# A change to a kernel

A Trainium2 kernel in raw Bass for eight cores. Each change is traced through the code before it is run; then its result is given, and at the end why.

## The inputs

From the reference program:

~~~python
kernel_name = 'mk_sandwich_d1_jaxref_1024_d296aa'
def setup_inputs(seed: int = 0):
    np.random.seed(seed)
    _w = jnp.asarray
    def _L0_attn_setup():
        import jax, jax.numpy as jnp
        import numpy as np
        D = 1024
        H = 16
        S = 2048
        B = 2
        LN_EPS = 1e-05
        key = jax.random.key(seed)
        ks = jax.random.split(key, 8)
        x = jax.random.normal(ks[0], (B, S, D), dtype=jnp.float32)
        W_w = jax.random.normal(ks[1], (3 * D, D), dtype=jnp.float32) * 0.02
        W_b = jnp.zeros((3 * D,), dtype=jnp.float32)
        proj_w = jax.random.normal(ks[2], (D, D), dtype=jnp.float32) * 0.02
        proj_b = jnp.zeros((D,), dtype=jnp.float32)
        ln_g = jnp.ones((D,), dtype=jnp.float32)
        ln_b = jnp.zeros((D,), dtype=jnp.float32)
        rpb = jax.random.normal(ks[3], (2 * S - 1, H), dtype=jnp.float32)
        return {'x': x, 'W_w': W_w, 'W_b': W_b, 'proj_w': proj_w, 'proj_b': proj_b, 'ln_g': ln_g, 'ln_b': ln_b, 'rpb': rpb}
    _L0_attn_in = _L0_attn_setup()
    def _L0_ffn_setup():
        import jax, jax.numpy as jnp
        import numpy as np
        HIDDEN = 1024
        INNER = 4096
        def _weight_quant(w):
            scale = 1.0 / jnp.clip(jnp.mean(jnp.abs(w)), 1e-05)
            wq = jnp.clip(jnp.round(w * scale), -1.0, 1.0) / scale
            return w + jax.lax.stop_gradient(wq - w)
        def _act_quant(x):
            scale = 127.0 / jnp.clip(jnp.max(jnp.abs(x), axis=-1, keepdims=True), 1e-05)
            xq = jnp.clip(jnp.round(x * scale), -128.0, 127.0) / scale
            return x + jax.lax.stop_gradient(xq - x)
        def _bitlinear(x, w):
            return jnp.einsum('bsi,oi->bso', _act_quant(x), _weight_quant(w))
        key = jax.random.key(seed)
        k0, k1, k2, k3 = jax.random.split(key, 4)
        x = jax.random.normal(k0, (4, 2048, HIDDEN), dtype=jnp.float32)
        w_gate = jax.random.normal(k1, (INNER, HIDDEN), dtype=jnp.float32) / np.sqrt(HIDDEN)
        w_up = jax.random.normal(k2, (INNER, HIDDEN), dtype=jnp.float32) / np.sqrt(HIDDEN)
        w_down = jax.random.normal(k3, (HIDDEN, INNER), dtype=jnp.float32) / np.sqrt(INNER)
        return {'x': x, 'w_gate': w_gate, 'w_up': w_up, 'w_down': w_down}
    _L0_ffn_in = _L0_ffn_setup()
    _d = {
        "L0_attn_x": _L0_attn_in["x"],
        "L0_attn_W_w": _L0_attn_in["W_w"],
        "L0_attn_W_b": _L0_attn_in["W_b"],
        "L0_attn_proj_w": _L0_attn_in["proj_w"],
        "L0_attn_proj_b": _L0_attn_in["proj_b"],
        "L0_attn_ln_g": _L0_attn_in["ln_g"],
        "L0_attn_ln_b": _L0_attn_in["ln_b"],
        "L0_attn_rpb": _L0_attn_in["rpb"],
        "L0_ffn_w_gate": _L0_ffn_in["w_gate"],
        "L0_ffn_w_up": _L0_ffn_in["w_up"],
        "L0_ffn_w_down": _L0_ffn_in["w_down"],
    }
    _x0 = _d["L0_attn_x"]
    _d["L0_attn_x"] = jax.random.normal(jax.random.fold_in(jax.random.key(seed), 1), (8, 2048, 1024), dtype=_x0.dtype)
    del _x0
    return _d
~~~

## The kernel

This version passes the check below. Parts that the changes do not touch are left out, as marked.

~~~python
import numpy as np
from contextlib import ExitStack
import concourse.bass as bass
import concourse.mybir as mybir
from concourse.ap import AP
from concourse.bass_utils import run_bass_kernel_spmd
from concourse.alu_op_type import AluOpType
F32 = mybir.dt.float32
BF16 = mybir.dt.bfloat16
F8 = mybir.dt.float8e4
I32 = mybir.dt.int32
AF = mybir.ActivationFunctionType
AX = mybir.AxisListType
OP = AluOpType
D = 1024
H = 16
INNER = 4096
S = 2048
NT = S // 128
# ... lines 20 to 25 stand in the diff
LAG = 2
def first_of_quarter(gg):
    return GROUPS[gg][2] == 0
# ... lines 29 to 32 left out
def end_of_quarter(q):
    return PER_PAIR * (q // 4) + (4, 12, 24, 40)[q % 4]
def columns(gg):
    _, qd, kt = GROUPS[gg]
    j = max(0, kt - 4 * qd)
    return 512 - 128 * j, 128 * j
# ... lines 39 to 44 stand in the diff
        order += [("q", 0, f), ("k", 0, f)]
# ... lines 46 to 56 stand in the diff
    return max(SMALL.index(("q", hp, qd)), SMALL.index(("k", hp, qd))) + 1
class Own:
    def __init__(self, sem):
        self.sem = sem
        self.n = 0
    def inc(self, ins):
        self.n += 1
        ins.then_inc(self.sem, 1)
    def wait(self, E):
        E.wait_ge(self.sem, self.n)
def build():
    nc = bass.Bass("TRN2", target_bir_lowering=False)
    def din(name, shape):
        return nc.dram_tensor(name, shape, F32, kind="ExternalInput").ap()
    x_in = din("x", [S, D])
# ... lines 72 to 76 left out
    projb_row = din("projb_row", [1, D])
    lng_row = din("lng_row", [1, D])
    lnb_row = din("lnb_row", [1, D])
    rpbmt = din("rpbmt", [H * R])
    wgT = din("wgT", [D, INNER])
    wuT = din("wuT", [D, INNER])
    wdT = din("wdT", [INNER, D])
    id_in = din("id_in", [128, 128])
    j_in = din("j_in", [128, 64])
# ... lines 86 to 93 stand in the diff
        def sem(nm):
            return st.enter_context(nc.semaphore(nm))
        def sems(nm, n):
            return [sem(nm + str(i)) for i in range(n)]
        v_own, a_own, p_own = sem("v_own"), sem("a_own"), sem("p_own")
        l_const, l_id, l_j, v_set, l_bv, l_rpb = (sem("l_const"), sem("l_id"), sem("l_j"), sem("v_set"), sem("l_bv"),
                                                  sem("l_rpb"))
        l_x, v_mvx, p_rsx, v_xn = sems("l_x", 4), sem("v_mvx"), sem("p_rsx"), sem("v_xn")
        t_xtr, a_xtr, l_wv, t_v, v_v = sem("t_xtr"), sem("a_xtr"), sem("l_wv"), sem("t_v"), sem("v_v")
        l_wqk, t_sm, a_sm = sems("l_wqk", 2), sem("t_sm"), sem("a_sm")
# ... lines 104 to 113 stand in the diff
                                                sem("a_xi"), sem("v_xq"))
        l_xt, l_gt = sem("l_xt"), sems("l_gt", 4)
        t_gu, a_silu, v_prod, v_sg, a_gi, v_gq = (sem("t_gu"), sem("a_silu"), sem("v_prod"), sem("v_sg"),
                                                  sem("a_gi"), sem("v_gq"))
        v_mvo, p_rso, a_o, p_fin, s_out = sem("v_mvo"), sem("p_rso"), sem("a_o"), sem("p_fin"), sem("s_out")
        place, offset = {}, {}
        def region(start, parts):
            for nm, shape, dt, size in parts:
                n = size * int(np.prod(shape[1:]))
                start = (start + 31) // 32 * 32
                place[nm] = nc.alloc_sbuf_tensor_at(nm, shape, dt, offset=start)
                offset[nm] = start
                start += n
# ... lines 127 to 133 stand in the diff
            ("mv1", [128, 2], F32, 4), ("rs1", [128, 1], F32, 4), ("mv2", [128, 2], F32, 4), ("rs2", [128, 1], F32, 4),
            ("mv3", [128, 2], F32, 4), ("rs3", [128, 1], F32, 4), ("c2", [128, NT], F32, 4), ("sx", [128, NT], F32, 4),
            ("rsg", [128, NT], F32, 4), ("rsu", [128, NT], F32, 4), ("mx", [128, 2, 4], F32, 4), ("mg", [128, 2], F32, 4),
            ("sg", [128, NT], F32, 4), ("rsd", [128, NT], F32, 4), ("mvo", [128, 2], F32, 4), ("rso", [128, 1], F32, 4),
            ("bo", [128, 1], F32, 4), ("to", [128, 1], F32, 4)])
# ... lines 139 to 162 stand in the diff
            "mv1", "rs1", "mv2", "rs2", "mv3", "rs3", "c2", "sx", "rsg", "rsu"))
        (mx, mg, sg, rsd, mvo, rso, bo, to) = (place[n] for n in ("mx", "mg", "sg", "rsd", "mvo", "rso", "bo", "to"))
        (oT, wproj_bf, wg_sb, x_sb, wv_bf, xn_fm, wu_sb, v_sb, k_sb, w2) = (place[n] for n in (
            "oT", "wproj_bf", "wg_sb", "x_sb", "wv_bf", "xn_fm", "wu_sb", "v_sb", "k_sb", "w2"))
        (p_sb, wqk_bf, osb, rec, chunk, c1, stage, xn_bf, bv_bc) = (place[n] for n in (
# ... lines 168 to 174 stand in the diff
            ps_v = [psum(m, f"ps_v{i}", [128, D]) for i in range(2)]
            ps_tr = [psum(m, f"ps_tr{i}", [128, D], BF16) for i in range(2)]
            ps_sm = [psum(m, f"ps_sm{i}", [128, 512]) for i in range(2)]
        with ExitStack() as m:
            ps_s = [psum(m, f"ps_s{i}", [128, 2, 512]) for i in range(2)]
            ps_o = psum(m, "ps_o", [128, 512])
            ps_den = psum(m, "ps_den", [128, 512])
        with ExitStack() as m:
# ... lines 183 to 190 stand in the diff
            return u - 128
        def row_block(mat, i):
            if mat == 2:
                return i * 128 * D, D
            return (i // 4) * 128 * INNER + (i % 4) * 1024, INNER
        def sync_program(E):
            for t in range(4):
                E.dma_start(out=x_sb[:, t, :], in_=x_in[t * 128:(t + 1) * 128, :]).then_inc(l_x[t], 16)
            E.dma_start(out=wb_sb[:], in_=wb_pc).then_inc(l_const, 16)
            E.dma_start(out=mask_sb[:], in_=mask_in).then_inc(l_const, 16)
            E.dma_start(out=bv_bc[:], in_=AP(wbv_row.tensor, 0, [[0, 128], [1, D]])).then_inc(l_bv, 16)
# ... lines 202 to 211 stand in the diff
                load_block(t - 4)
            def store_block(u):
                _, mat, i = unit(u)
# ... lines 215 to 253 stand in the diff
                E.dma_start(out=wd_sb[:, pi % 4, :, :],
                            in_=AP(wd_dram.tensor, (pi % 8) * 512 * D, [[D, 128], [128 * D, 4], [1, D]])
                            ).then_inc(l_wd[pi % 4], 16)
            def load_x(t):
                if t < NT:
                    E.wait_ge(v_x1, t)
                    E.dma_start(out=xr[:], in_=x_in[t * 128:(t + 1) * 128, :]).then_inc(l_xr, 16)
            def store_out(t):
                E.wait_ge(p_fin, t + 1)
                E.dma_start(out=out[t * 128:(t + 1) * 128, :], in_=ob[:]).then_inc(s_out, 16)
            def transpose_xq(t):
                E.wait_ge(v_xq, t + 1)
                if t >= 2:
                    E.wait_ge(t_gu, 8 * (t - 1))
                E.dma_start(out=xq_fm[:, t % 2, :, :], in_=xq_tm[:], transpose=True).then_inc(l_xt, 16)
            def transpose_gu(t, j):
                E.wait_ge(v_gq, 4 * t + j + 1)
# ... lines 271 to 280 stand in the diff
                transpose_gu(t - 1, 0)
                transpose_gu(t - 1, 1)
                if t >= 2:
# ... lines 284 to 296 left out
        def gpsimd_program(E):
# ... lines 298 to 306 left out
            def mask_bias(hp):
# ... lines 308 to 310 left out
                E.tensor_tensor(w2[:, hp % 2, 0:128], w2[:, hp % 2, 0:128], mask_sb[:], OP.add).then_inc(p_w2, 1)
            E.dma_start(out=id_bf[:], in_=id_in).then_inc(l_id, 16)
# ... lines 313 to 315 left out
            E.dma_start(out=j_bf[:], in_=j_in).then_inc(l_j, 16)
# ... lines 317 to 319 left out
            for t in range(NT):
                E.wait_ge(v_mvx, t + 1)
                own.inc(E.tensor_scalar(rsx[:, t:t + 1], mvx[:, t, 1:2], 1e-5, None, OP.add))
                own.wait(E)
                own.inc(E.tensor_tensor(rsx[:, t:t + 1], rsx[:, t:t + 1], neghalf[:], OP.pow))
                own.wait(E)
                own.inc(E.tensor_scalar(nbx[:, t:t + 1], mvx[:, t, 0:1], -1.0, None, OP.mult))
                own.wait(E)
                E.tensor_tensor(nbx[:, t:t + 1], nbx[:, t:t + 1], rsx[:, t:t + 1], OP.mult).then_inc(p_rsx, 1)
            def normalize(quarter):
                hp, qd = divmod(quarter, 4)
# ... lines 331 to 336 stand in the diff
            mask_bias(0)
            mask_bias(1)
            E.wait_ge(t_sm, small_done(0, 3))
            load_qk(2)
# ... lines 341 to 346 stand in the diff
                if hp + 2 < NP:
                    E.wait_ge(t_s, PER_PAIR * (hp + 1))
                    load_bias(hp + 2)
# ... lines 350 to 360 stand in the diff
                own.wait(E)
                own.inc(E.tensor_tensor(to[:], to[:], rsd[:, t:t + 1], OP.mult))
                own.wait(E)
                own.inc(E.tensor_scalar(to[:], to[:], 1e-5, None, OP.add))
                own.wait(E)
                own.inc(E.tensor_tensor(to[:], to[:], neghalf[:], OP.pow))
                own.wait(E)
                own.inc(E.tensor_tensor(rso[:], to[:], rsd[:, t:t + 1], OP.mult))
                own.wait(E)
                own.inc(E.tensor_tensor(to[:], mvo[:, 0:1], rso[:], OP.mult))
                own.wait(E)
                E.tensor_tensor(bo[:], c2[:, t:t + 1], to[:], OP.subtract).then_inc(p_rso, 1)
            def add_residual(t):
                E.wait_ge(a_o, t + 1)
# ... lines 375 to 385 stand in the diff
                if t + 1 < NT:
                    rstd(t + 1, mv1, rs1, v_mv1, p_rs1)
                    rstd(t + 1, mv2, rs2, v_mv2, p_rs2)
                    rstd(t + 1, mv3, rs3, v_mv3, p_rs3)
                    add_bias(t + 2)
        def tensor_program(E):
            E.wait_ge(l_id, 16)
            E.wait_ge(v_set, 1)
            def transpose_x(t):
                E.wait_ge(v_xn, t + 1)
                if t >= 2:
                    E.wait_ge(a_xtr, t - 1)
                for c in range(8):
                    mm = E.transpose(ps_tr[t % 2][:, c * 128:(c + 1) * 128], xn_bf[:, t % 2, c * 128:(c + 1) * 128], id_bf[:])
                mm.then_inc(t_xtr, 1)
            def values(t):
# ... lines 402 to 406 left out
                for kc in range(8):
                    for fh in range(2):
                        mm = E.matmul(ps_v[t % 2][:, fh * 512:(fh + 1) * 512], xn_fm[:, kc, t * 128:(t + 1) * 128],
                                      wv_bf[:, kc, fh * 512:(fh + 1) * 512], start=(kc == 0), stop=(kc == 7))
                mm.then_inc(t_v, 1)
            def small(n):
# ... lines 413 to 418 stand in the diff
                for kc in range(8):
                    mm = E.matmul(ps_sm[n % 2][:], wqk_bf[:, a % 2, "qk".index(kind), kc, :],
                                  xn_fm[:, kc, f * 512:(f + 1) * 512], start=(kc == 0), stop=(kc == 7))
                mm.then_inc(t_sm, 1)
# ... lines 423 to 433 left out
            def scores(gg):
                hp, qd, kt = GROUPS[gg]
# ... lines 436 to 442 left out
                if first_of_quarter(gg):
                    E.wait_ge(a_sm, small_done(hp, qd))
# ... lines 445 to 451 left out
                for s in range(2):
                    for c in range(2):
                        mm = E.matmul(ps_s[gg % 2][64 * c:64 * c + 64, s, 0:n], j_bf[64 * s:64 * s + 64, :],
                                      w2[64 * s:64 * s + 64, hp % 2, b0 + 64 - 64 * c:b0 + 64 - 64 * c + n],
                                      start=False, stop=True)
                mm.then_inc(t_s, 1)
            def weigh_values(gg):
                hp, qd, kt = GROUPS[gg]
# ... lines 460 to 462 left out
                if kt == 0:
                    if quarter == 0:
                        E.wait_ge(a_xtr, NT)
                    else:
                        E.wait_ge(a_ln, quarter)
                        E.wait_ge(a_osb, quarter)
                first, last = kt == 0, kt == 4 * qd + 3
                for s in range(2):
                    E.matmul(ps_o[64 * s:64 * s + 64, j:512], v_sb[:, kt, hp * 128 + 64 * s:hp * 128 + 64 * s + 64],
                             p_sb[:, gg % 3, s, 0:n], start=first, stop=last)
                for s in range(2):
# ... lines 474 to 479 stand in the diff
                    scores(gg)
# ... lines 481 to 495 stand in the diff
                    E.wait_ge(l_xt, 16 * (t + 1))
                if i >= 2:
                    E.wait_ge(a_silu, i - 1)
# ... lines 499 to 502 left out
                for kc in range(8):
                    mm = E.matmul(ps_u[k % 2][:], xq_fm[:, t % 2, kc, :], wu_sb[:, kc, k * 512:(k + 1) * 512],
                                  start=(kc == 0), stop=(kc == 7))
                mm.then_inc(t_gu, 1)
            def down(t, i):
# ... lines 508 to 512 left out
                for kc in range(4 * i, 4 * i + 4):
                    for fh in range(2):
                        mm = E.matmul(ps_dn[:, fh * 512:(fh + 1) * 512], gq_fm[:, kc, :],
# ... lines 516 to 542 stand in the diff
                E.bn_stats(st6[:, t % 2, 0:6], x_sb[:, t % 4, 0:512])
                own.inc(E.bn_stats(st6[:, t % 2, 6:12], x_sb[:, t % 4, 512:1024]))
                own.wait(E)
                E.bn_aggr(mvx[:, t, :], st6[:, t % 2, :]).then_inc(v_mvx, 1)
            def norm_x(t):
# ... lines 548 to 550 left out
                E.tensor_scalar(xn_bf[:, t % 2, :], x_sb[:, t % 4, :], mvx[:, t, 0:1], rsx[:, t:t + 1],
                                OP.subtract, OP.mult).then_inc(v_xn, 1)
            def keep_values(t):
                E.wait_ge(t_v, t + 1)
                if t == 0:
# ... lines 556 to 573 stand in the diff
                    E.tensor_reduce(wsum[:, mat:mat + 1], wacc[:, mat, :], AX.X, OP.add).then_inc(v_wsum, 1)
            def below(u):
                _, mat, i = unit(u)
# ... lines 577 to 598 stand in the diff
                    sum_block(u)
                    return
                below(u)
# ... lines 602 to 606 left out
            for t in range(NT):
# ... lines 608 to 610 left out
                if t == 0:
                    E.wait_ge(l_const, 32)
                    E.tensor_scalar(wbq_sb[:], wb_sb[:, 0:8], 1.0 / 32.0, None, OP.mult).then_inc(v_set, 1)
# ... lines 614 to 618 left out
                keep_values(t)
            for u in range(U_EARLY, NU):
                weight_unit(u)
# ... lines 622 to 630 stand in the diff
                own.wait(E)
                E.bn_aggr(mv[:], st6[:, 0, :]).then_inc(done, 1)
            def stats_y(t):
                E.wait_ge(v_y, 2 * t + 2)
                row_stats(yb, mv1, v_mv1)
            def norm_y(t):
                E.wait_ge(p_rs1, t + 1)
                own.inc(E.scalar_tensor_tensor(yb[:], yb[:], mv1[:, 0:1], g_bc[:], OP.subtract, OP.mult))
                own.wait(E)
                own.inc(E.scalar_tensor_tensor(yb[:], yb[:], rs1[:], b_bc[:], OP.mult, OP.add))
                own.wait(E)
# ... lines 642 to 648 stand in the diff
                E.scalar_tensor_tensor(x1b[:, t % 3, :], yb[:], rs2[:], xr[:], OP.mult, OP.add).then_inc(v_x1, 1)
                E.wait_ge(v_x1, t + 1)
                row_stats(x1b[:, t % 3, :], mv3, v_mv3)
            def scale_x1(t):
                s1 = sx[:, t:t + 1]
                E.wait_ge(p_rs3, t + 1)
                own.inc(E.tensor_scalar(yb[:], x1b[:, t % 3, :], mv3[:, 0:1], rs3[:], OP.subtract, OP.mult))
                own.wait(E)
                own.inc(E.reduce_max(s1, yb[:], axis=AX.X, apply_absolute_value=True))
                own.wait(E)
                own.inc(E.tensor_scalar(s1, s1, 1e-5, None, OP.max))
                own.wait(E)
                E.scalar_tensor_tensor(rsg[:, t:t + 1], s1, 1.0 / 127.0, mw[:, 0:1], OP.mult, OP.mult)
                own.inc(E.scalar_tensor_tensor(rsu[:, t:t + 1], s1, 1.0 / 127.0, mw[:, 1:2], OP.mult, OP.mult))
                own.wait(E)
                own.inc(E.reciprocal(s1, s1))
# ... lines 665 to 673 stand in the diff
                if t and k % 2 == 0:
                    E.wait_ge(v_gq, 4 * (t - 1) + k // 2 + 1)
                E.tensor_tensor(gu[:, k * 512:(k + 1) * 512], g_act[:, k % 2, :], ps_u[k % 2][:], OP.mult).then_inc(v_prod, 1)
# ... lines 677 to 681 left out
            def scale_gu(t):
                own.wait(E)
                own.inc(E.reduce_max(mg[:, 0:1], mx[:, t % 2, :], axis=AX.X))
                own.wait(E)
                own.inc(E.tensor_scalar(mg[:, 1:2], mg[:, 0:1], rsu[:, t:t + 1], 1e-5, OP.mult, OP.max))
                own.wait(E)
                E.scalar_tensor_tensor(rsd[:, t:t + 1], mg[:, 1:2], 1.0 / 127.0, mw[:, 2:3], OP.mult, OP.mult)
                own.inc(E.reciprocal(mg[:, 0:1], mg[:, 1:2]))
                own.wait(E)
                E.scalar_tensor_tensor(sg[:, t:t + 1], mg[:, 0:1], 127.0, rsu[:, t:t + 1], OP.mult, OP.mult).then_inc(v_sg, 1)
            def round_gu(t, j):
# ... lines 693 to 697 left out
                E.tensor_copy(gq_tm[:, j % 2, :], gu_i[:, j * 1024:(j + 1) * 1024]).then_inc(v_gq, 1)
            def stats_out(t):
                E.wait_ge(t_wd, 8 * t + 8)
# ... lines 701 to 714 stand in the diff
                    product(t, 0)
                if t >= 2:
# ... lines 717 to 755 left out
        def scalar_program(E):
            own = Own(a_own)
            def keep_small(n):
                kind, a, f = SMALL[n]
                E.wait_ge(t_sm, n + 1)
                cols = slice(f * 512, (f + 1) * 512)
# ... lines 762 to 767 stand in the diff
                    E.activation(k_sb[:, a % 2, cols], ps_sm[n % 2][:], AF.Identity, bias=wb_sb[:, 8 + a:9 + a], scale=1.0
                                 ).then_inc(a_sm, 1)
            for t in range(NT):
                E.wait_ge(t_xtr, t + 1)
                E.activation(xn_fm[:, :, t * 128:(t + 1) * 128], ps_tr[t % 2][:].rearrange("p (a b) -> p a b", a=8),
                             AF.Identity, scale=1.0).then_inc(a_xtr, 1)
# ... lines 774 to 780 left out
            def exp_scores(gg):
                n, _ = columns(gg)
                E.wait_ge(t_s, gg + 1)
                if gg >= 3:
                    E.wait_ge(t_pv, gg - 2)
                E.activation(p_sb[:, gg % 3, :, 0:n], ps_s[gg % 2][:, :, 0:n], AF.Exp, scale=1.0).then_inc(a_exp, 1)
            def take_output(quarter):
                E.wait_ge(t_pv, end_of_quarter(quarter))
                if quarter:
                    E.wait_ge(p_o, quarter)
                E.activation(rec[:], ps_den[:], AF.Ln, scale=1.0).then_inc(a_ln, 1)
# ... lines 792 to 810 stand in the diff
                E.activation(yb_i[:], yb[:], AF.Identity, scale=sx[:, t:t + 1]).then_inc(a_xi, 1)
            def silu(t, k):
# ... lines 813 to 816 left out
                E.activation(g_act[:, k % 2, :], ps_g[k % 2][:], AF.Silu, scale=rsg[:, t:t + 1]).then_inc(a_silu, 1)
            def integers_gu(t, j):
                if j == 0:
                    E.wait_ge(v_sg, t + 1)
                cols = slice(j * 1024, (j + 1) * 1024)
                E.activation(gu_i[:, cols], gu[:, cols], AF.Identity, scale=sg[:, t:t + 1]).then_inc(a_gi, 1)
            def scale_out(t):
                E.wait_ge(p_rso, t + 1)
# ... lines 825 to 833 stand in the diff
                if t >= 2:
                    scale_out(t - 2)
# ... lines 836 to 909 left out
~~~

## The check

Each version is built for the chip and then run in the instruction-level simulator with its race detector on. The run must end, and the outputs must be finite and agree with the reference within bounds. A version can fail by a data race, a semaphore race, a deadlock, NaN or inf, wrong values, a read of memory that it has not written, or a refusal by the build. The simulator fills memory that was never written with NaN and refuses most reads of bytes that still belong to an earlier tile.

## Change 1, to the kernel above

~~~diff
--- before.py
+++ after.py
@@ -20,6 +20,7 @@
 NP = H // 2
 R = 2 * S - 1
 NEG = -1.0e30
+MAGIC = 12582912.0
 GROUPS = [(hp, qd, kt) for hp in range(NP) for qd in range(4) for kt in range(4 * qd + 4)]
 NG = len(GROUPS)
 PER_PAIR = NG // NP
@@ -39,6 +40,20 @@
 UNITS = [("sum", 0), ("sum", 1), ("sum", 2), ("quant", 0), ("quant", 1), ("quant", 2)]
 NU = 32 * len(UNITS)
 U_EARLY = 10
+def block_slots():
+    order = list(range(4, 12)) + list(range(4))
+    slots = [u % 4 if u < 14 or u >= 96 else order[(u - 14) % 12] for u in range(NU)]
+    before, turn, last, count = [], [], {}, {}
+    for u, k in enumerate(slots):
+        before.append(last.get(k))
+        count[k] = count.get(k, 0) + 1
+        turn.append(count[k])
+        last[k] = u
+    return slots, before, turn
+SLOT, BEFORE, TURN = block_slots()
+MEAN_AT = (112, 165, 218)
+FIRST_PROJ = PER_PAIR * (NP - 1) + 11
+UP_AT = PER_PAIR * (NP - 1) + 6
 def small_uses():
     order, at = [], {}
     for f in range(4):
@@ -46,11 +61,14 @@
     for gg in range(NG):
         hp, qd, kt = GROUPS[gg]
         if hp + 1 < NP and kt == 2 * qd + 1:
-            at[gg] = len(order)
+            at.setdefault(gg, []).append(len(order))
             order.append(("k", hp + 1, qd))
         if hp + 1 < NP and last_of_quarter(gg):
-            at[gg] = len(order)
+            at.setdefault(gg, []).append(len(order))
             order.append(("q", hp + 1, qd))
+        if gg in MEAN_AT:
+            at.setdefault(gg, []).append(len(order))
+            order.append(("mean", MEAN_AT.index(gg), 0))
     return order, at
 SMALL, SMALL_AT = small_uses()
 def small_done(hp, qd):
@@ -86,8 +104,7 @@
     mask_in = din("mask_in", [128, 128])
     out = nc.dram_tensor("out", [S, D], F32, kind="ExternalOutput").ap()
     rpb_dram = nc.dram_tensor("rpb_bf", [H * R], BF16, kind="Internal").ap()
-    wu_dram = nc.dram_tensor("wu_q", [D, INNER], F8, kind="Internal").ap()
-    mean_dram = nc.dram_tensor("mean_w", [3, 128], F32, kind="Internal").ap()
+    wu_dram = nc.dram_tensor("wu_q", [D, INNER // 2], BF16, kind="Internal").ap()
     wd_dram = nc.dram_tensor("wd_q", [INNER, D], F8, kind="Internal").ap()
     st = ExitStack()
     with st:
@@ -104,10 +121,10 @@
         l_w2, p_w2 = sems("l_w2", 2), sem("p_w2")
         t_s, a_exp, t_pv, a_ln, a_rec, a_osb, p_o = (sem("t_s"), sem("a_exp"), sem("t_pv"), sem("a_ln"),
                                                      sem("a_rec"), sem("a_osb"), sem("p_o"))
-        l_ch, v_wu, v_c1, s_st = sems("l_ch", 4), sem("v_wu"), sem("v_c1"), sems("s_st", 4)
-        v_wsum, s_mean, l_mean, v_mean = sem("v_wsum"), sem("s_mean"), sem("l_mean"), sem("v_mean")
+        l_ch, v_wu, v_c1, s_st = sems("l_ch", 12), sem("v_wu"), sem("v_c1"), sems("s_st", 4)
+        v_wsum, v_mean = sem("v_wsum"), sem("v_mean")
         l_wp, l_wu, l_wd, t_wd = sem("l_wp"), sem("l_wu"), sems("l_wd", 4), sem("t_wd")
-        l_bc, l_xr, a_xpb, p_xpb = sem("l_bc"), sem("l_xr"), sem("a_xpb"), sem("p_xpb")
+        l_bc, l_first, l_xr, a_xpb, p_xpb = sem("l_bc"), sem("l_first"), sem("l_xr"), sem("a_xpb"), sem("p_xpb")
         t_pj, v_y, v_mv1, p_rs1, v_mv2, p_rs2 = (sem("t_pj"), sem("v_y"), sem("v_mv1"), sem("p_rs1"),
                                                  sem("v_mv2"), sem("p_rs2"))
         v_x1, v_mv3, p_rs3, v_sx, a_xi, v_xq = (sem("v_x1"), sem("v_mv3"), sem("p_rs3"), sem("v_sx"),
@@ -127,7 +144,7 @@
             return start
         e0 = region(16512, [
             ("id_bf", [128, 128], BF16, 2), ("j_bf", [128, 64], BF16, 2), ("ones_bf", [128, 64], BF16, 2),
-            ("wrow", [128, 3, 128], F32, 4), ("wb_sb", [128, 24], F32, 4), ("wbq_sb", [128, 8], F32, 4),
+            ("ones_f", [128, 128], F32, 4), ("wb_sb", [128, 24], F32, 4), ("wbq_sb", [128, 8], F32, 4),
             ("neghalf", [128, 1], F32, 4), ("mvx", [128, NT, 2], F32, 4), ("rsx", [128, NT], F32, 4),
             ("nbx", [128, NT], F32, 4), ("st6", [128, 2, 12], F32, 4), ("wacc", [128, 3, 32], F32, 4),
             ("wsum", [128, 3], F32, 4), ("mw", [128, 3], F32, 4), ("th", [128, 3], F32, 4), ("nth", [128, 3], F32, 4),
@@ -139,24 +156,30 @@
         e1 = region(e0, [("oT", [128, NP, S], BF16, 2), ("wproj_bf", [128, 8, D], BF16, 2)])
         e2 = region(e1, [("wg_sb", [128, 8, INNER], F8, 1)])
         region(e1, [("x_sb", [128, 4, D], F32, 4), ("wv_bf", [128, 8, D], BF16, 2)])
+        region(e1, [("chunk_more", [128, 8, D], F32, 4)])
         e3 = region(e2, [("xn_fm", [128, 8, S], BF16, 2)])
         region(e2, [("wu_sb", [128, 8, INNER], F8, 1)])
+        region(e2, [("wu_pairs", [128, 8, INNER // 2], BF16, 2)])
         e4 = region(e3, [("v_sb", [128, NT, D], BF16, 2), ("k_sb", [128, 2, S], BF16, 2), ("w2", [128, 2, S + 64], BF16, 2)])
         e5 = region(e4, [("p_sb", [128, 3, 2, 512], BF16, 2), ("osb", [128, 512], F32, 4),
                          ("rec", [128, 512], F32, 4), ("wqk_bf", [128, 2, 2, 8, 128], BF16, 2), ("chunk", [128, 4, D], F32, 4),
                          ("c1", [128, 2, D], BF16, 2), ("stage", [128, 4, D], F8, 1)])
+        region(offset["stage"], [("stage_pairs", [128, 4, D // 2], BF16, 2)])
         region(e4, [("xn_bf", [128, 2, D], BF16, 2), ("bv_bc", [128, D], F32, 4)])
         e6 = region(e5, [("mask_sb", [128, 128], F32, 4)])
-        e7 = region(e3, [("wd_sb", [128, 4, 4, D], F8, 1), ("xr", [128, D], F32, 4), ("yb", [128, D], F32, 4),
-                         ("x1b", [128, 3, D], F32, 4), ("xq_tm", [128, D], BF16, 2), ("xq_fm", [128, 2, 8, 128], BF16, 2),
-                         ("gu", [128, INNER], F32, 4), ("g_act", [128, 2, 512], BF16, 2), ("gq_tm", [128, 2, D], BF16, 2),
-                         ("gq_fm", [128, 32, 128], BF16, 2), ("ob", [128, D], F32, 4),
-                         ("g_bc", [128, D], F32, 4), ("b_bc", [128, D], F32, 4), ("pb_bc", [128, D], F32, 4)])
-        assert max(e6, e7) <= 229344, (e6, e7)
+        region(offset["v_sb"], [("wd_sb", [128, 4, 4, D], F8, 1), ("gu", [128, INNER], F32, 4)])
+        region(offset["k_sb"], [("xr", [128, D], F32, 4), ("gq_tm", [128, 2, D], BF16, 2)])
+        region(offset["w2"], [("pb_bc", [128, D], F32, 4)])
+        region(offset["w2"] + 2 * (S + 64), [("ob", [128, D], F32, 4)])
+        region(offset["p_sb"], [("gq_fm", [128, 32, 128], BF16, 2)])
+        region(offset["wqk_bf"], [("g_bc", [128, D], F32, 4), ("b_bc", [128, D], F32, 4)])
+        region(offset["chunk"], [("yb", [128, D], F32, 4), ("x1b", [128, 3, D], F32, 4)])
+        region(offset["c1"], [("xq_tm", [128, D], BF16, 2), ("xq_fm", [128, 2, 8, 128], BF16, 2), ("g_act", [128, 2, 512], BF16, 2)])
+        assert e6 <= 229344 and 4 * (S + 64) <= offset["p_sb"] - offset["w2"], e6
         region(offset["yb"], [("yb_i", [128, D], I32, 4)])
         region(offset["gu"], [("gu_i", [128, INNER], I32, 4)])
-        (id_bf, j_bf, ones_bf, wrow, wb_sb, wbq_sb, neghalf, mask_sb) = (place[n] for n in (
-            "id_bf", "j_bf", "ones_bf", "wrow", "wb_sb", "wbq_sb", "neghalf", "mask_sb"))
+        (id_bf, j_bf, ones_bf, ones_f, wb_sb, wbq_sb, neghalf, mask_sb) = (place[n] for n in (
+            "id_bf", "j_bf", "ones_bf", "ones_f", "wb_sb", "wbq_sb", "neghalf", "mask_sb"))
         (mvx, rsx, nbx, st6, wacc, wsum, mw, th, nth) = (place[n] for n in (
             "mvx", "rsx", "nbx", "st6", "wacc", "wsum", "mw", "th", "nth"))
         (mv1, rs1, mv2, rs2, mv3, rs3, c2, sx, rsg, rsu) = (place[n] for n in (
@@ -168,7 +191,8 @@
             "p_sb", "wqk_bf", "osb", "rec", "chunk", "c1", "stage", "xn_bf", "bv_bc"))
         (wd_sb, xr, yb, x1b, xq_tm, xq_fm, gu, g_act, gq_tm, gq_fm, ob) = (place[n] for n in (
             "wd_sb", "xr", "yb", "x1b", "xq_tm", "xq_fm", "gu", "g_act", "gq_tm", "gq_fm", "ob"))
-        (g_bc, b_bc, pb_bc, yb_i, gu_i) = (place[n] for n in ("g_bc", "b_bc", "pb_bc", "yb_i", "gu_i"))
+        (g_bc, b_bc, pb_bc, yb_i, gu_i, chunk_more, wu_pairs, stage_pairs) = (place[n] for n in (
+            "g_bc", "b_bc", "pb_bc", "yb_i", "gu_i", "chunk_more", "wu_pairs", "stage_pairs"))
         def psum(stack, nm, shape, dt=F32):
             return stack.enter_context(nc.psum_tensor(nm, shape, dt))
         with ExitStack() as m:
@@ -183,8 +207,10 @@
             ps_g = [psum(m, f"ps_g{i}", [128, 512]) for i in range(2)]
             ps_u = [psum(m, f"ps_u{i}", [128, 512]) for i in range(2)]
             ps_dn = psum(m, "ps_dn", [128, D])
-            ps_pj = psum(m, "ps_pj", [128, 512])
+            ps_pj = [psum(m, f"ps_pj{i}", [128, 512]) for i in range(2)]
         NSMALL = len(SMALL)
+        def held(u):
+            return chunk[:, SLOT[u], :] if SLOT[u] < 4 else chunk_more[:, SLOT[u] - 4, :]
         def unit(u):
             return UNITS[u // 32] + (u % 32,)
         def staged(u):
@@ -202,10 +228,13 @@
             def load_block(u):
                 _, mat, i = unit(u)
                 at, step = row_block(mat, i)
-                if u >= 4:
-                    E.wait_ge(v_wu, u - 3)
-                E.dma_start(out=chunk[:, u % 4, :], in_=AP((wgT, wuT, wdT)[mat].tensor, at, [[step, 128], [1, 1024]])
-                            ).then_inc(l_ch[u % 4], 16)
+                if BEFORE[u] is not None:
+                    E.wait_ge(v_wu, BEFORE[u] + 1)
+                elif u >= 4:
+                    E.wait_ge(v_xn, NT)
+                    E.wait_ge(t_v, NT)
+                E.dma_start(out=held(u), in_=AP((wgT, wuT, wdT)[mat].tensor, at, [[step, 128], [1, 1024]])
+                            ).then_inc(l_ch[SLOT[u]], 16)
             for t in range(4, NT):
                 E.wait_ge(v_xn, t - 3)
                 E.dma_start(out=x_sb[:, t % 4, :], in_=x_in[t * 128:(t + 1) * 128, :]).then_inc(l_x[t % 4], 16)
@@ -215,39 +244,17 @@
                 at, step = row_block(mat, i)
                 k = staged(u)
                 E.wait_ge(v_wu, u + 1)
-                E.dma_start(out=AP((None, wu_dram, wd_dram)[mat].tensor, at, [[step, 128], [1, 1024]]),
-                            in_=stage[:, k % 4, :]).then_inc(s_st[k % 4], 16)
-            def store_sum(mat):
-                E.wait_ge(v_wsum, mat + 1)
-                E.dma_start(out=AP(mean_dram.tensor, mat * 128, [[1, 128], [1, 1]]), in_=wsum[:, mat:mat + 1]).then_inc(s_mean, 16)
-            def load_sums(mat):
-                E.wait_ge(s_mean, 16 * (mat + 1))
-                E.dma_start(out=wrow[:, mat, :], in_=AP(mean_dram.tensor, mat * 128, [[0, 128], [1, 128]])).then_inc(l_mean, 16)
+                if mat == 1:
+                    to, held_as = AP(wu_dram.tensor, at // 2, [[step // 2, 128], [1, 512]]), stage_pairs
+                else:
+                    to, held_as = AP(wd_dram.tensor, at, [[step, 128], [1, 1024]]), stage
+                E.dma_start(out=to, in_=held_as[:, k % 4, :]).then_inc(s_st[k % 4], 16)
             for u in range(NT - 4, NU):
                 load_block(u)
                 if u - 4 >= 128:
                     store_block(u - 4)
-                if u in (36, 68, 100):
-                    store_sum((u - 36) // 32)
-                if u in (40, 72, 104):
-                    load_sums((u - 40) // 32)
             for u in range(NU - 4, NU):
                 store_block(u)
-            E.wait_ge(t_sm, NSMALL)
-            for i in range(4):
-                E.wait_ge(s_st[i], 16 * 8)
-            for i in range(2):
-                E.dma_start(out=wu_sb[:, 4 * i:4 * i + 4, :],
-                            in_=AP(wu_dram.tensor, i * 512 * INNER, [[INNER, 128], [128 * INNER, 4], [1, INNER]])
-                            ).then_inc(l_wu, 16)
-            E.wait_ge(t_pv, NG)
-            E.wait_ge(p_o, 4 * NP)
-            for i in range(4):
-                E.wait_ge(s_st[i], 16 * 16)
-            E.dma_start(out=xr[:], in_=x_in[0:128, :]).then_inc(l_xr, 16)
-            E.dma_start(out=pb_bc[:], in_=AP(projb_row.tensor, 0, [[0, 128], [1, D]])).then_inc(l_bc, 16)
-            E.dma_start(out=g_bc[:], in_=AP(lng_row.tensor, 0, [[0, 128], [1, D]])).then_inc(l_bc, 16)
-            E.dma_start(out=b_bc[:], in_=AP(lnb_row.tensor, 0, [[0, 128], [1, D]])).then_inc(l_bc, 16)
             def load_down(pi):
                 if pi >= 4:
                     E.wait_ge(t_wd, pi - 3)
@@ -271,10 +278,14 @@
                 if t:
                     E.wait_ge(t_wd, 8 * (t - 1) + 2 * j + 2)
                 E.dma_start(out=gq_fm[:, 8 * j:8 * j + 8, :], in_=gq_tm[:, j % 2, :], transpose=True).then_inc(l_gt[j], 16)
+            load_x(1)
+            transpose_xq(0)
+            E.wait_ge(t_pv, NG)
+            E.wait_ge(p_o, 4 * NP)
+            for i in range(4):
+                E.wait_ge(s_st[i], 16 * 16)
             for pi in range(4):
                 load_down(pi)
-            load_x(1)
-            transpose_xq(0)
             load_x(2)
             transpose_xq(1)
             for t in range(1, NT + 1):
@@ -331,6 +342,11 @@
                 E.wait_ge(a_osb, quarter + 1)
                 E.wait_ge(a_rec, quarter + 1)
                 E.tensor_tensor(oT[:, hp, qd * 512:(qd + 1) * 512], osb[:], rec[:], OP.mult).then_inc(p_o, 1)
+            def rstd(n, mv, rs, got, done):
+                E.wait_ge(got, n + 1)
+                own.inc(E.tensor_scalar(rs[:], mv[:, 1:2], 1e-5, None, OP.add))
+                own.wait(E)
+                E.tensor_tensor(rs[:], rs[:], neghalf[:], OP.pow).then_inc(done, 1)
             E.wait_ge(l_rpb, 16)
             load_bias(0)
             load_bias(1)
@@ -341,6 +357,11 @@
             E.dma_start(out=wproj_bf[:], in_=AP(wprojT.tensor, 0, [[D, 128], [128 * D, 8], [1, D]])).then_inc(l_wp, 16)
             for hp in range(NP):
                 for qd in range(4):
+                    if 4 * hp + qd == 4 * NP - 2:
+                        rstd(0, mv1, rs1, v_mv1, p_rs1)
+                        rstd(0, mv2, rs2, v_mv2, p_rs2)
+                    if 4 * hp + qd == 4 * NP - 1:
+                        rstd(0, mv3, rs3, v_mv3, p_rs3)
                     normalize(4 * hp + qd)
                     if qd == 1 and hp >= 1 and hp + 1 < NP:
                         mask_bias(hp + 1)
@@ -350,11 +371,13 @@
                 if hp + 3 < NP:
                     E.wait_ge(t_sm, small_done(hp + 1, 3))
                     load_qk(hp + 3)
-            def rstd(n, mv, rs, got, done):
-                E.wait_ge(got, n + 1)
-                own.inc(E.tensor_scalar(rs[:], mv[:, 1:2], 1e-5, None, OP.add))
-                own.wait(E)
-                E.tensor_tensor(rs[:], rs[:], neghalf[:], OP.pow).then_inc(done, 1)
+                if hp == NP - 2:
+                    E.wait_ge(t_sm, NSMALL)
+                    E.wait_ge(t_s, PER_PAIR * (NP - 1))
+                    E.dma_start(out=xr[:], in_=x_in[0:128, :]).then_inc(l_first, 16)
+                    E.dma_start(out=pb_bc[:], in_=AP(projb_row.tensor, 0, [[0, 128], [1, D]])).then_inc(l_bc, 16)
+                    E.dma_start(out=g_bc[:], in_=AP(lng_row.tensor, 0, [[0, 128], [1, D]])).then_inc(l_bc, 16)
+                    E.dma_start(out=b_bc[:], in_=AP(lnb_row.tensor, 0, [[0, 128], [1, D]])).then_inc(l_bc, 16)
             def rstd_out(t):
                 E.wait_ge(v_mvo, t + 1)
                 own.inc(E.tensor_tensor(to[:], mvo[:, 1:2], rsd[:, t:t + 1], OP.mult))
@@ -375,11 +398,10 @@
                 E.tensor_tensor(ob[:], ob[:], x1b[:, t % 3, :], OP.add).then_inc(p_fin, 1)
             def add_bias(t):
                 if t < NT:
-                    E.wait_ge(a_xpb, t + 1)
+                    E.wait_ge(a_xpb, t)
                     E.tensor_tensor(yb[:], yb[:], pb_bc[:], OP.add).then_inc(p_xpb, 1)
-            E.wait_ge(l_bc, 48)
-            add_bias(0)
-            for t in range(-1, NT + 2):
+            add_bias(1)
+            for t in range(NT + 2):
                 if t >= 2:
                     rstd_out(t - 2)
                     add_residual(t - 2)
@@ -413,6 +435,10 @@
                 kind, a, f = SMALL[n]
                 if n >= 2:
                     E.wait_ge(a_sm, n - 1)
+                if kind == "mean":
+                    E.wait_ge(v_wsum, a + 1)
+                    E.matmul(ps_sm[n % 2][:, 0:1], ones_f[:], wsum[:, a:a + 1], start=True, stop=True).then_inc(t_sm, 1)
+                    return
                 if a == 0:
                     E.wait_ge(a_xtr, 4 * f + 4)
                 E.wait_ge(l_wqk[a % 2], 16 * (a // 2 + 1))
@@ -474,6 +500,14 @@
                     mm = E.matmul(ps_den[64 * s:64 * s + 64, j:512], ones_bf[:], p_sb[:, gg % 3, s, 0:n],
                                   start=first, stop=last)
                 mm.then_inc(t_pv, 1)
+            def project(t, fh):
+                i = 2 * t + fh
+                if i >= 2:
+                    E.wait_ge(v_y, i - 1)
+                for hp in range(NP):
+                    mm = E.matmul(ps_pj[fh][:], oT[:, hp, t * 128:(t + 1) * 128], wproj_bf[:, hp, fh * 512:(fh + 1) * 512],
+                                  start=(hp == 0), stop=(hp == NP - 1))
+                mm.then_inc(t_pj, 1)
             E.wait_ge(l_j, 16)
             for gg in range(NG + LAG):
                 if gg < NG:
@@ -481,15 +515,14 @@
                 if gg >= LAG:
                     weigh_values(gg - LAG)
                     if gg - LAG in SMALL_AT:
-                        small(SMALL_AT[gg - LAG])
-            def project(t, fh):
-                i = 2 * t + fh
-                if i:
-                    E.wait_ge(v_y, i)
-                for hp in range(NP):
-                    mm = E.matmul(ps_pj[:], oT[:, hp, t * 128:(t + 1) * 128], wproj_bf[:, hp, fh * 512:(fh + 1) * 512],
-                                  start=(hp == 0), stop=(hp == NP - 1))
-                mm.then_inc(t_pj, 1)
+                        for n in SMALL_AT[gg - LAG]:
+                            small(n)
+                    if gg - LAG == FIRST_PROJ:
+                        E.wait_ge(l_wp, 16)
+                        E.wait_ge(p_o, 4 * NP - 3)
+                        E.wait_ge(a_sm, NSMALL)
+                        project(0, 0)
+                        project(0, 1)
             def gate_up(t, k):
                 i = 8 * t + k
                 if k == 0:
@@ -516,27 +549,26 @@
                                       wd_sb[:, pi % 4, kc - 4 * i, fh * 512:(fh + 1) * 512],
                                       start=(kc == 0), stop=(kc == 31))
                 mm.then_inc(t_wd, 1)
-            E.wait_ge(l_wp, 16)
-            E.wait_ge(p_o, 4 * NP)
-            E.wait_ge(a_sm, NSMALL)
-            project(0, 0)
-            project(0, 1)
             E.wait_ge(l_wu, 32)
-            E.wait_ge(v_wu, NU)
+            E.wait_ge(v_wu, 128)
             E.wait_ge(a_exp, NG)
-            E.wait_ge(a_ln, 4 * NP)
-            E.wait_ge(a_osb, 4 * NP)
             for t in range(NT + 1):
                 for k in range(8):
                     if t < NT:
                         gate_up(t, k)
                     if k < 2 and t + 1 < NT:
+                        if t == 0 and k == 0:
+                            E.wait_ge(p_o, 4 * NP)
                         project(t + 1, k)
+                    if t == 1 and k == 1:
+                        E.wait_ge(a_ln, 4 * NP)
+                        E.wait_ge(a_osb, 4 * NP)
                     if t and k >= 2:
                         for i in ((0,), (1,), (2,), (3,), (4, 5), (6, 7))[k - 2]:
                             down(t - 1, i)
         def vector_program(E):
             own = Own(v_own)
+            E.memset(ones_f[:], 1.0)
             E.memset(ones_bf[:], 1.0).then_inc(v_set, 1)
             def stats_x(t):
                 E.wait_ge(l_x[t % 4], 16 * (t // 4 + 1))
@@ -556,18 +588,16 @@
                     E.wait_ge(l_bv, 16)
                 E.tensor_tensor(v_sb[:, t, :], ps_v[t % 2][:], bv_bc[:], OP.add).then_inc(v_v, 1)
             def mean_of(mat):
-                E.wait_ge(l_mean, 16 * (mat + 1))
-                own.inc(E.tensor_reduce(mw[:, mat:mat + 1], wrow[:, mat, :], AX.X, OP.add))
-                own.wait(E)
-                own.inc(E.tensor_scalar(mw[:, mat:mat + 1], mw[:, mat:mat + 1], 1.0 / float(D * INNER), 1e-5, OP.mult, OP.max))
+                E.wait_ge(a_sm, SMALL.index(("mean", mat, 0)) + 1)
+                own.inc(E.tensor_scalar(mw[:, mat:mat + 1], mw[:, mat:mat + 1], 1e-5, None, OP.max))
                 own.wait(E)
                 E.tensor_scalar(th[:, mat:mat + 1], mw[:, mat:mat + 1], 0.5, None, OP.mult)
                 E.tensor_scalar(nth[:, mat:mat + 1], mw[:, mat:mat + 1], -0.5, None, OP.mult).then_inc(v_mean, 1)
                 E.wait_ge(v_mean, mat + 1)
             def sum_block(u):
                 _, mat, i = unit(u)
-                E.wait_ge(l_ch[u % 4], 16 * (u // 4 + 1))
-                E.tensor_reduce(wacc[:, mat, i:i + 1], chunk[:, u % 4, :], AX.X, OP.add,
+                E.wait_ge(l_ch[SLOT[u]], 16 * TURN[u])
+                E.tensor_reduce(wacc[:, mat, i:i + 1], held(u), AX.X, OP.add,
                                 apply_absolute_value=True).then_inc(v_wu, 1)
                 if i == 31:
                     E.wait_ge(v_wu, u + 1)
@@ -577,22 +607,24 @@
                 k = u - 96
                 if i == 0:
                     mean_of(mat)
-                E.wait_ge(l_ch[u % 4], 16 * (u // 4 + 1))
+                E.wait_ge(l_ch[SLOT[u]], 16 * TURN[u])
                 if k >= 2:
                     E.wait_ge(v_wu, u - 1)
-                E.tensor_scalar(c1[:, k % 2, :], chunk[:, u % 4, :], nth[:, mat:mat + 1], None, OP.is_lt).then_inc(v_c1, 1)
+                E.tensor_scalar(c1[:, k % 2, :], held(u), nth[:, mat:mat + 1], None, OP.is_lt).then_inc(v_c1, 1)
             def ternary(u):
                 _, mat, i = unit(u)
                 k = u - 96
                 E.wait_ge(v_c1, k + 1)
                 if mat == 0:
+                    if i == 0:
+                        E.wait_ge(v_wu, 96)
                     dst = wg_sb[:, i // 4, (i % 4) * 1024:(i % 4) * 1024 + 1024]
                 else:
                     j = staged(u)
                     dst = stage[:, j % 4, :]
                     if j >= 4:
                         E.wait_ge(s_st[j % 4], 16 * (j // 4))
-                E.scalar_tensor_tensor(dst, chunk[:, u % 4, :], th[:, mat:mat + 1], c1[:, k % 2, :], OP.is_gt, OP.subtract,
+                E.scalar_tensor_tensor(dst, held(u), th[:, mat:mat + 1], c1[:, k % 2, :], OP.is_gt, OP.subtract,
                                        saturate=False).then_inc(v_wu, 1)
             def weight_unit(u):
                 if u < 96:
@@ -622,9 +654,9 @@
             def add_proj(t, fh):
                 cols = slice(fh * 512, (fh + 1) * 512)
                 E.wait_ge(t_pj, 2 * t + fh + 1)
-                if fh == 0:
-                    E.wait_ge(p_xpb, t + 1)
-                E.tensor_tensor(yb[:, cols], ps_pj[:], yb[:, cols], OP.add).then_inc(v_y, 1)
+                if t and fh == 0:
+                    E.wait_ge(p_xpb, t)
+                E.tensor_tensor(yb[:, cols], ps_pj[fh][:], yb[:, cols], OP.add).then_inc(v_y, 1)
             def row_stats(of, mv, done):
                 E.bn_stats(st6[:, 0, 0:6], of[:, 0:512])
                 own.inc(E.bn_stats(st6[:, 0, 6:12], of[:, 512:1024]))
@@ -642,7 +674,8 @@
                 row_stats(yb, mv2, v_mv2)
             def residual(t):
                 E.wait_ge(p_rs2, t + 1)
-                E.wait_ge(l_xr, 16 * (t + 1))
+                if t:
+                    E.wait_ge(l_xr, 16 * t)
                 if t >= 3:
                     E.wait_ge(p_fin, t - 2)
                 E.scalar_tensor_tensor(c2[:, t:t + 1], mv2[:, 0:1], -1.0, rs2[:], OP.mult, OP.mult)
@@ -665,9 +698,8 @@
                 own.wait(E)
                 E.tensor_scalar(s1, s1, 127.0, None, OP.mult).then_inc(v_sx, 1)
             def round_x1(t):
-                E.wait_ge(a_xi, t + 1)
-                if t:
-                    E.wait_ge(l_xt, 16 * t)
+                E.wait_ge(a_xi, t)
+                E.wait_ge(l_xt, 16 * t)
                 E.tensor_copy(xq_tm[:], yb_i[:]).then_inc(v_xq, 1)
             def product(t, k):
                 E.wait_ge(a_silu, 8 * t + k + 1)
@@ -701,14 +733,23 @@
                 if t:
                     E.wait_ge(p_rso, t)
                 row_stats(ps_dn, mvo, v_mvo)
+            E.wait_ge(l_first, 16)
             E.wait_ge(l_bc, 48)
+            E.wait_ge(v_wu, NU)
+            own.inc(E.tensor_scalar(yb[:], xr[:], rsx[:, 0:1], nbx[:, 0:1], OP.mult, OP.add))
+            own.wait(E)
+            own.inc(E.tensor_tensor(yb[:], yb[:], pb_bc[:], OP.add))
+            own.wait(E)
             add_proj(0, 0)
             add_proj(0, 1)
             stats_y(0)
             norm_y(0)
             residual(0)
             scale_x1(0)
-            round_x1(0)
+            E.wait_ge(v_sx, 1)
+            own.inc(E.tensor_scalar(yb[:], yb[:], sx[:, 0:1], MAGIC, OP.mult, OP.add))
+            own.wait(E)
+            E.tensor_scalar(xq_tm[:], yb[:], MAGIC, None, OP.subtract).then_inc(v_xq, 1)
             for t in range(NT + 2):
                 nxt = t + 1 < NT
                 if t < NT:
@@ -762,6 +803,8 @@
                 if kind == "q":
                     E.activation(oT[:, a, cols], ps_sm[n % 2][:], AF.Identity, bias=wbq_sb[:, a:a + 1], scale=1.0 / 32.0
                                  ).then_inc(a_sm, 1)
+                elif kind == "mean":
+                    E.activation(mw[:, a:a + 1], ps_sm[n % 2][:, 0:1], AF.Identity, scale=1.0 / float(D * INNER)).then_inc(a_sm, 1)
                 elif kind == "k":
                     if a >= 2:
                         E.wait_ge(t_s, PER_PAIR * (a - 1))
@@ -792,19 +835,29 @@
                 E.activation(osb[:], ps_o[:], AF.Identity, scale=1.0).then_inc(a_osb, 1)
                 E.wait_ge(a_ln, quarter + 1)
                 E.activation(rec[:], rec[:], AF.Exp, scale=-1.0).then_inc(a_rec, 1)
+            def load_up():
+                E.wait_ge(t_sm, NSMALL)
+                for i in range(4):
+                    E.wait_ge(s_st[i], 16 * 8)
+                for i in range(2):
+                    E.dma_start(out=wu_pairs[:, 4 * i:4 * i + 4, :],
+                                in_=AP(wu_dram.tensor, i * 512 * INNER // 2,
+                                       [[INNER // 2, 128], [128 * INNER // 2, 4], [1, INNER // 2]])).then_inc(l_wu, 16)
             for gg in range(NG + LAG):
                 if gg < NG:
                     exp_scores(gg)
                 if gg >= LAG and last_of_quarter(gg - LAG):
                     take_output(quarter_of(gg - LAG))
                 if gg >= LAG and gg - LAG in SMALL_AT:
-                    keep_small(SMALL_AT[gg - LAG])
+                    for n in SMALL_AT[gg - LAG]:
+                        keep_small(n)
+                if gg == UP_AT:
+                    load_up()
             def norm_of_x(t):
                 if t >= NT:
                     return
-                E.wait_ge(l_xr, 16 * (t + 1))
-                if t:
-                    E.wait_ge(v_xq, t)
+                E.wait_ge(l_xr, 16 * t)
+                E.wait_ge(v_xq, t)
                 E.activation(yb[:], xr[:], AF.Identity, bias=nbx[:, t:t + 1], scale=rsx[:, t:t + 1]).then_inc(a_xpb, 1)
             def integers_x(t):
                 E.wait_ge(v_sx, t + 1)
@@ -825,9 +878,9 @@
                 if t:
                     E.wait_ge(s_out, 16 * t)
                 E.activation(ob[:], ps_dn[:], AF.Identity, bias=bo[:], scale=rso[:]).then_inc(a_o, 1)
-            norm_of_x(0)
-            integers_x(0)
             norm_of_x(1)
+            for i in range(4):
+                E.wait_ge(s_st[i], 16 * 16)
             for t in range(NT + 2):
                 if t < NT:
                     silu(t, 0)
~~~

### Trace

1. Hunks in order.
- Constants: MAGIC, `block_slots` (12 load slots), MEAN_AT, FIRST_PROJ=291, UP_AT=286.
- `small_uses`: lists per gg, plus three "mean" entries.
- DRAM: `wu_dram` becomes BF16 pairs; `mean_dram` goes.
- Semaphores: `l_ch` 4 to 12, `l_first` new, `s_mean` and `l_mean` gone.
- SBUF: `ones_f` for `wrow`, `chunk_more`, `wu_pairs`, `stage_pairs`; late buffers laid over attention buffers.
- PSUM: `ps_pj` becomes two banks.
- Sync: new load waits, pair stores, reordered tail.
- GpSimd: early rstd(0), first x and broadcast loads.
- Tensor: mean matmul, project(0) inside attention.
- Vector: new mean, first row block done locally.
- Scalar: mean copy, `load_up`, round 0 removed.

2. Load slots. u=0..13 use u%4; u=14..21 use 4..11; 22..25 use 0..3, with BEFORE 12, 13, 10, 11. At the end, u=94 and 95 hold slots 0 and 1, u=84 and 85 slots 2 and 3; u=96..99 wait for those. Can two loads share a semaphore in flight? `E.wait_ge(v_wu, BEFORE[u] + 1)` means the old block was read, hence landed. The reader waits `16 * TURN[u]`, the per-slot count. Consistent.

3. `chunk_more` is 8·4096 = 32768 bytes at e1, exactly x_sb (16384) plus wv_bf (16384), and wg_sb. First loads wait `v_xn` NT and `t_v` NT, the last readers of those two. Does sync stall there? Vector's early units are 0..9, whose loads are already issued, and all x loads precede; u=12 and 13 need v_wu 9 and 10, reached inside the NT loop. The ternary write to wg_sb waits `v_wu` 96, after every chunk_more read; u≥96 uses only slots 0..3. No overlap remains.

4. Means. gg 112, 165, 218 give kt 8 (qd 3), 1 (qd 1), 6 (qd 2); none collides with a k or q entry, and the lists would hold both anyway. Tensor waits `v_wsum` a+1; vector reaches unit 96 with no mean needed, so no cycle. Mean 0 is awaited at u=96, and `mean_of` waits the matching a_sm count. ones.T @ wsum puts the total on all 128 partitions; scalar scales by 1/4194304, vector takes the max. Operands are both fp32 in SBUF, output one fp32 column of a bank, start=True. ps_sm[n%2] is freed by `a_sm, n - 1`. `ones_f` is set on the vector queue ahead of the `ones_bf` memset that raises v_set; the tensor read also follows v_wsum, much later in that queue.

5. Pairs. Row block offset at//2, step 2048, 512 elements; stage slot 1024 bytes = 512 BF16. Load offset i·512·4096//2 matches. Ternary bytes pair into finite BF16 patterns, and a same-dtype DMA copies bytes. `load_up` on scalar at gg 286 waits t_sm NSMALL (last small follows gg 279, so xn_fm is finished) and s_st 128 on each. A ninth store on a slot follows the `s_st` 16·8 wait of its ternary, so the count is unambiguous. Those stores depend on means 0, 1 and 2, all earlier. No hang there.

6. Overlays. xr is k_sb slot 0 (4096 bytes): last user hp 6, and GpSimd waits t_s 280. pb_bc 4096 fits w2 slot 0 (4224), same wait. g_bc plus b_bc 8192 equals wqk_bf, t_sm NSMALL. gq_tm is k_sb slot 1 and ob w2 slot 1, written only behind gate_up, behind all scores. wd_sb and gu are 16384 each over v_sb 32768: load_down waits t_pv NG; gu follows a gate_up matmul issued after the last weigh_values, and the Trainium skill's TensorE page says MATMULs complete in program order. gq_fm 8192 covers p_sb 6144 plus osb 2048, behind t_pv NG and p_o 32.

7. yb and x1b cover chunk exactly; vector waits `v_wu, NU` first. xq_tm is c1[0]; xq_fm slot 0 is bytes 2048..4096, that is c1[1]; slot 1 is stage 0 and 1; g_act is stage 2 and 3. Is transpose_xq(0), now issued before the s_st waits, a race with stores? It writes only slot 0, in c1, whose readers ended before v_xq 1. transpose_xq(1) and scalar's silu both follow s_st 256. Closed.

8. PSUM. ps_v 0-3, ps_tr 4-5, ps_sm 6-7; ps_s 0-3, ps_o 4, ps_den 5; ps_g 0-1, ps_u 2-3, ps_dn 4-5, ps_pj 6-7. project(0) inside attention meets only ps_sm, closed by `a_sm, NSMALL`. It reads oT columns 0..127 for all hp, up to quarter 28: p_o 29 covers quarters 0..28. gate_up waits a_exp NG; ps_dn waits a_ln and a_osb 32 at t=1, k=1, before the first down at k=2. project i waits v_y i-1, which is the reader of the same bank at i-2.

9. Deadlock around early rstd(0). GpSimd before normalize(30) waits v_mv1; vector needs t_pj, tensor needs p_o 29, already given. Vector also needs l_first and l_bc, issued after hp 6, whose wait on the last small needs no later GpSimd work: take_output(28) needs p_o 28. mv2 follows, then normalize(30), then mv3 before normalize(31). Scalar's take_output(31) needs only p_o 31. The chain advances.

10. Shifted counts. l_xr now starts at load_x(1): waits 16·t in residual and norm_of_x agree. a_xpb and a_xi start at t=1: add_bias waits t, round_x1 waits t, add_proj waits p_xpb t. v_xq and v_sx still start at 0, since vector raises both. GpSimd lost its `l_bc` wait; add_bias(1) waits a_xpb 1, which follows v_xq 1, which follows vector's l_bc 48. That order is transitive and suffices. load_x(1) overwrites xr after v_x1 1, after both vector reads.

11. First block values. xr·rsx+nbx plus pb_bc equals the scalar route. nbx is raised by the same p_rsx instruction; the wait in norm_x is in left-out lines, but norm_x reads rsx. MAGIC is 1.5·2^23: adding it in fp32 rounds |v|≤127 to an integer, and subtracting gives values exact in BF16. Each dependent step has an own.wait or v_sx wait. norm_of_x(1) rewrites yb only after v_xq 1.

12. Space and semaphores. ones_f is smaller than wrow; e6 does not grow, and the w2 assertion holds (8448). Semaphores rise by 7 net.

13. Weighing: nothing failed. The riskiest access is the early xq_fm transpose over c1 beside live stage stores, closed by slot 0 lying wholly in c1 and by `E.wait_ge(v_wu, NU)`. The fp32 mean matmul and unseen loop lines leave some doubt. A pass is expected.

Verdict before the run: it passes the check (chance of passing: 80 in 100).

### Result

The version read memory that it had not written, or went out of bounds.

~~~text
RuntimeError: Attempt to read data for sbuf tensor stage_pairs_96 (id: 59) accessed memory that's potentially conflicting with
  - stage_95 (line 141, 
~~~

## Trying a fix

The message, cut after `(line 141,`, refuses a read through `stage_pairs_96`, id 59, because the bytes conflict with `stage_95`. Line 141 belongs to `stage_95` and is the allocation line in `region`. `ternary` writes `stage[:, j % 4, :]`. For `mat == 1`, `store_block` waits `v_wu`, then reads the same bytes through `stage_pairs`, which nothing wrote. The new `held_as` choice sets this off: timing and offsets agree, but ownership does not. `load_up` repeats the slip, writing `wu_pairs` while `gate_up` reads `wu_sb`. A repair has to write and read each buffer through one tensor. The F8 names fit both `ternary` and the matmul, so the two views go, and `wu_dram` and its DMAs return to F8 elements. The early load on the scalar queue stays.

~~~diff
--- before.py
+++ after.py
@@ -105,5 +105,5 @@
     out = nc.dram_tensor("out", [S, D], F32, kind="ExternalOutput").ap()
     rpb_dram = nc.dram_tensor("rpb_bf", [H * R], BF16, kind="Internal").ap()
-    wu_dram = nc.dram_tensor("wu_q", [D, INNER // 2], BF16, kind="Internal").ap()
+    wu_dram = nc.dram_tensor("wu_q", [D, INNER], F8, kind="Internal").ap()
     wd_dram = nc.dram_tensor("wd_q", [INNER, D], F8, kind="Internal").ap()
     st = ExitStack()
@@ -160,10 +160,8 @@
         e3 = region(e2, [("xn_fm", [128, 8, S], BF16, 2)])
         region(e2, [("wu_sb", [128, 8, INNER], F8, 1)])
-        region(e2, [("wu_pairs", [128, 8, INNER // 2], BF16, 2)])
         e4 = region(e3, [("v_sb", [128, NT, D], BF16, 2), ("k_sb", [128, 2, S], BF16, 2), ("w2", [128, 2, S + 64], BF16, 2)])
         e5 = region(e4, [("p_sb", [128, 3, 2, 512], BF16, 2), ("osb", [128, 512], F32, 4),
                          ("rec", [128, 512], F32, 4), ("wqk_bf", [128, 2, 2, 8, 128], BF16, 2), ("chunk", [128, 4, D], F32, 4),
                          ("c1", [128, 2, D], BF16, 2), ("stage", [128, 4, D], F8, 1)])
-        region(offset["stage"], [("stage_pairs", [128, 4, D // 2], BF16, 2)])
         region(e4, [("xn_bf", [128, 2, D], BF16, 2), ("bv_bc", [128, D], F32, 4)])
         e6 = region(e5, [("mask_sb", [128, 128], F32, 4)])
@@ -192,6 +190,6 @@
         (wd_sb, xr, yb, x1b, xq_tm, xq_fm, gu, g_act, gq_tm, gq_fm, ob) = (place[n] for n in (
             "wd_sb", "xr", "yb", "x1b", "xq_tm", "xq_fm", "gu", "g_act", "gq_tm", "gq_fm", "ob"))
-        (g_bc, b_bc, pb_bc, yb_i, gu_i, chunk_more, wu_pairs, stage_pairs) = (place[n] for n in (
-            "g_bc", "b_bc", "pb_bc", "yb_i", "gu_i", "chunk_more", "wu_pairs", "stage_pairs"))
+        (g_bc, b_bc, pb_bc, yb_i, gu_i, chunk_more) = (place[n] for n in (
+            "g_bc", "b_bc", "pb_bc", "yb_i", "gu_i", "chunk_more"))
         def psum(stack, nm, shape, dt=F32):
             return stack.enter_context(nc.psum_tensor(nm, shape, dt))
@@ -245,9 +243,6 @@
                 k = staged(u)
                 E.wait_ge(v_wu, u + 1)
-                if mat == 1:
-                    to, held_as = AP(wu_dram.tensor, at // 2, [[step // 2, 128], [1, 512]]), stage_pairs
-                else:
-                    to, held_as = AP(wd_dram.tensor, at, [[step, 128], [1, 1024]]), stage
-                E.dma_start(out=to, in_=held_as[:, k % 4, :]).then_inc(s_st[k % 4], 16)
+                E.dma_start(out=AP((None, wu_dram, wd_dram)[mat].tensor, at, [[step, 128], [1, 1024]]),
+                            in_=stage[:, k % 4, :]).then_inc(s_st[k % 4], 16)
             for u in range(NT - 4, NU):
                 load_block(u)
@@ -841,7 +836,7 @@
                     E.wait_ge(s_st[i], 16 * 8)
                 for i in range(2):
-                    E.dma_start(out=wu_pairs[:, 4 * i:4 * i + 4, :],
-                                in_=AP(wu_dram.tensor, i * 512 * INNER // 2,
-                                       [[INNER // 2, 128], [128 * INNER // 2, 4], [1, INNER // 2]])).then_inc(l_wu, 16)
+                    E.dma_start(out=wu_sb[:, 4 * i:4 * i + 4, :],
+                                in_=AP(wu_dram.tensor, i * 512 * INNER,
+                                       [[INNER, 128], [128 * INNER, 4], [1, INNER]])).then_inc(l_wu, 16)
             for gg in range(NG + LAG):
                 if gg < NG:
~~~

`stage` and `wu_sb` are now each written and read under their own name, so both ownership conflicts disappear. The F8 patterns cover the same bytes, every semaphore count stays, and SBUF space is unchanged. The other overlays, such as `yb`, `xq_fm` and `gu`, are rewritten under the name that reads them. The main risk is a later fault that the early stop hid: a race in the shifted first row block, or the fp32 mean matmul. Chance of passing: 77 in 100.

The patched version passed the check.

The pass confirms that giving `stage` one name removes the refusal. The address and order of the bytes moved are as before, so the patch quiets the ownership check and cures no data hazard; a chip run was not made. It gives up the BF16 pairing of `wu_dram` and its two DMAs. The `wu_pairs` hunk was never run alone, so a refusal there is not proven.

## Why change 1 failed

The check's own text decides: it refuses most reads of bytes that still belong to an earlier tile, and here `stage` wrote the bytes that `stage_pairs` read. Before the change, `stage` was both written and stored, and `wu_sb` both loaded and read. Only the checker objects: slot k is bytes 1024·k to 1024·k+1023 under either name, `v_wu` orders the write before the store, and both DMA sides are BF16, so no cast arises.

The trace in hindsight. Step 5 went wrong. It closed on "a same-dtype DMA copies bytes", which settles byte values and addresses but not which tensor owns the bytes.

A search of the printed code for `stage_pairs` finds its placement, its unpacking and one use as a DMA source, with no write. `wu_pairs` has a write but no read, and `wu_sb` has a read in `gate_up` but no printed write left. The check's wording on an earlier tile's bytes would then have given the forecast. In the overlays of step 6, each new name is written before it is read. Step 13 therefore ranked the wrong access as riskiest. The counts in steps 2, 6, 8 and 12 hold on recount, and the patched version showed no second fault.

To carry over. When a change reinterprets live SBUF bytes by placing a second tensor at the same offset, list for each name its writer and its reader; this simulator refuses most reads under a name that did not write the bytes, even when the address and the order are right, while writing and reading through one tensor passed here.
